# A change to a kernel

A Trainium2 kernel in raw Bass. Each change is traced through the code before it is run; then its result is given, and at the end why.

## The inputs

From the reference program:

~~~python
kernel_name = 'mk_rec_standalone_d1_rec_r8_e3acd2'
_drawn_inputs = setup_inputs
def setup_inputs(seed: int=0):
    np.random.seed(seed)
    _w = jnp.asarray
    def _rec_inputs():
        import jax
        import jax.numpy as jnp
        _rk = jax.random.key(seed)
        r_x0 = -0.000292821 + 1.00034 * jax.random.normal(jax.random.fold_in(_rk, 1), (512, 32, 64), jnp.float32)
        return r_x0
    r_x0 = _rec_inputs()
    def _L0_rec_setup():
        import jax, jax.numpy as jnp
        import numpy as np
        BATCH, FIELD, EMB = (256, 32, 64)
        LAYER_SIZES = [64, 64, 64]
        OUT_DIM = 1
        FINAL_DIM = sum(LAYER_SIZES)
        def _cin_layer(W, b, xk, x0):
            return jnp.einsum('ohm,bhd,bmd->bod', W, xk, x0) + b[None, :, None]
        key = jax.random.key(seed)
        ks = jax.random.split(key, 10)
        inp = {'x0': jax.random.normal(ks[0], (BATCH, FIELD, EMB), dtype=jnp.float32), 'W1': jax.random.normal(ks[1], (LAYER_SIZES[0], FIELD, FIELD), dtype=jnp.float32) * 0.05, 'b1': jax.random.normal(ks[2], (LAYER_SIZES[0],), dtype=jnp.float32) * 0.05, 'W2': jax.random.normal(ks[3], (LAYER_SIZES[1], LAYER_SIZES[0], FIELD), dtype=jnp.float32) * 0.05, 'b2': jax.random.normal(ks[4], (LAYER_SIZES[1],), dtype=jnp.float32) * 0.05, 'W3': jax.random.normal(ks[5], (LAYER_SIZES[2], LAYER_SIZES[1], FIELD), dtype=jnp.float32) * 0.05, 'b3': jax.random.normal(ks[6], (LAYER_SIZES[2],), dtype=jnp.float32) * 0.05, 'W_out': jax.random.normal(ks[7], (FINAL_DIM, OUT_DIM), dtype=jnp.float32) * 0.05, 'b_out': jax.random.normal(ks[8], (OUT_DIM,), dtype=jnp.float32) * 0.05}
        return inp
    _L0_rec_all = _L0_rec_setup()
    _L0_rec_in = {k: v for k, v in _L0_rec_all.items() if k in ('W1', 'b1', 'W2', 'b2', 'W3', 'b3', 'W_out', 'b_out')}
    del _L0_rec_all
    return {'r_x0': r_x0, 'L0_rec_W1': _L0_rec_in['W1'], 'L0_rec_b1': _L0_rec_in['b1'], 'L0_rec_W2': _L0_rec_in['W2'], 'L0_rec_b2': _L0_rec_in['b2'], 'L0_rec_W3': _L0_rec_in['W3'], 'L0_rec_b3': _L0_rec_in['b3'], 'L0_rec_W_out': _L0_rec_in['W_out'], 'L0_rec_b_out': _L0_rec_in['b_out']}
def setup_inputs(seed=0):
    import zlib
    import numpy as np
    out = dict(_drawn_inputs(seed))
    spreads = {}
    factors = {'L0_rec_b2': 6.441}
    for name, (base, spread) in spreads.items():
        noise = np.random.default_rng([zlib.crc32(name.encode()), seed]).standard_normal(out[name].shape)
        drawn = base * np.exp(spread * noise) if base else spread * noise
        out[name] = jnp.asarray(drawn.astype(out[name].dtype))
    for name, factor in factors.items():
        out[name] = (out[name] * factor).astype(out[name].dtype)
    return out
~~~

## The kernel

This version passes the check below.

~~~python
from contextlib import ExitStack
import numpy as np
import concourse.bass as bass
from concourse import mybir
F32 = mybir.dt.float32
F32R = mybir.dt.float32r
ALU = mybir.AluOpType
ACT = mybir.ActivationFunctionType
AX_X = mybir.AxisListType.X
P = 128
FIELDS = 32
UNITS = 64
QUADS = P // FIELDS
BASE = 8
CC, DD, AC, AD = range(4)
TILES = 4
BANK = 512
KINDS = 4
MIX, MIX_HALF, EXCESS_C, EXCESS_D = range(4)
SHARE = 0.5
def apart(t):
    return np.arange(1, QUADS + 1) + (QUADS if t == DD else 0)
def constants():
    row, col = np.arange(P)[:, None], np.arange(P)[None, :]
    is_x, is_square = row < 2 * FIELDS, col >= 2 * FIELDS
    def sums(index, fields, t):
        near = (index + BASE) % FIELDS == fields % FIELDS
        far = (index + BASE + apart(t)[index // FIELDS]) % FIELDS == fields % FIELDS
        return near | far
    first = np.where(row < 2 * FIELDS, sums(col, row, CC), sums(col, row, DD))
    rolls = np.concatenate([is_x & sums(col, row, t) for t in (CC, DD)] + [first], 1)
    excess = [-1.0 * (is_square & sums(row, col, t)) for t in (CC, DD)]
    unit = np.eye(UNITS)
    mix = np.block([[unit * SHARE, unit * SHARE], [unit / SHARE, -unit / SHARE]])
    turns = np.concatenate([mix, *excess], 1)
    g = np.arange(QUADS)[None, :]
    sign = np.where(row < UNITS, 0.25, -0.25)
    picks = [sign * (g == quad) for quad in range(QUADS)] + [row // FIELDS == g]
    return turns.astype(np.float32), rolls.astype(np.float32), np.concatenate(picks, 1).astype(np.float32)
def build(nc, x, W1, b1, W2, b2, W3, b3, W_out, b_out, turns_in, rolls_in, picks_in, y):
    BATCH, _, EMB = x.shape
    BJ = 16
    COLS = BJ * EMB
    HALVES = COLS // BANK
    GRANULES = BATCH // (QUADS * BJ)
    CHUNKS = GRANULES * QUADS
    MM = FIELDS * FIELDS
    HALF = FIELDS // 2
    WIDE = FIELDS + HALF
    with ExitStack() as ctx:
        def sb(name, shape, dt=F32):
            return ctx.enter_context(nc.sbuf_tensor(name, shape, dt))
        def sem(name):
            return ctx.enter_context(nc.semaphore(name))
        acc = ctx.enter_context(nc.psum_tensor("acc", [P, 4, BANK], F32))
        sums = ctx.enter_context(nc.psum_tensor("sums", [P, 2, HALVES, BANK], F32))
        sb("unused", [P, 480])
        x_all = sb("x_all", [P, GRANULES * COLS])
        x_rep = sb("x_rep", [P, QUADS, COLS])
        parts = sb("parts", [P, 2, KINDS, COLS])
        stack = sb("stack", [P, QUADS, COLS], F32R)
        z = sb("z", [P, 2, 2, COLS])
        z_hi = sb("z_hi", [P, 2, TILES, COLS], F32R)
        z_lo = sb("z_lo", [P, 2, TILES, COLS], F32R)
        uv = sb("uv", [P, 2, COLS])
        w_hi = sb("w_hi", [P, TILES, P], F32R)
        w_lo = sb("w_lo", [P, TILES, P], F32R)
        rolls = sb("rolls", [P, 2, P], F32R)
        low_hi = sb("low_hi", [P, P], F32R)
        low_lo = sb("low_lo", [P, P], F32R)
        uv_sum = sb("uv_sum", [P, QUADS, GRANULES * BJ])
        x_sum = sb("x_sum", [P, GRANULES * BJ])
        turns = sb("turns", [P, 4, P])
        rolls_f = sb("rolls_f", [P, 3 * P])
        picks = sb("picks", [P, QUADS + 1, QUADS])
        cols = sb("cols", [P, 8])
        w3_col = sb("w3_col", [P, 1])
        v_w2 = sb("v_w2", [P, WIDE + 1])
        v_rep = sb("v_rep", [UNITS, QUADS, FIELDS])
        low = sb("low", [P, KINDS, FIELDS])
        sym = sb("sym", [P, TILES * QUADS, FIELDS])
        eight = sb("eight", [P, FIELDS])
        w_sq = sb("w_sq", [P, 2, P])
        beta = sb("beta", [P, 2])
        beta_pick = sb("beta_pick", [P, QUADS])
        b23 = sb("b23", [P, P])
        w23 = sb("w23", [P, QUADS])
        y_sb = sb("y_sb", [P, QUADS])
        ROW = 2 * FIELDS
        setup = x_all[:, 3 * COLS:]
        wg = setup[:, 0:WIDE * ROW]
        w3_sb = setup[:, 3 * MM:4 * MM]
        w2_sb = setup[:, 4 * MM:5 * MM]
        w1_sb = z[0:UNITS, 1, 0, 0:MM].rearrange("p (r c) -> p r c", c=FIELDS)
        rows = wg.rearrange("p (r c) -> p r c", c=ROW)
        def pair_weights(base, distances, transposed):
            step = ROW if transposed else 1
            first = base * (ROW + 1) + distances.start * step
            return bass.AP(wg.tensor, wg.offset + first, [list(wg.ap[0]), [step, len(distances)], [ROW + 1, FIELDS]])
        w3_in = [sem(f"w3_in{half}") for half in range(2)]
        w2_in, w1_in = [sem(f"w2_in{half}") for half in range(2)], sem("w1_in")
        w3_col_in, w2_col_in, cols_late_in, rolls_in_sb = sem("w3_col_in"), sem("w2_col_in"), sem("cols_late_in"), sem("rolls_in_sb")
        low_zero, table_in, rolls_ready = sem("low_zero"), sem("table_in"), sem("rolls_ready")
        v_done, v_copied, v_copied_low, v_whole = sem("v_done"), sem("v_copied"), sem("v_copied_low"), sem("v_whole")
        g_done, g_copied, g_copied_low, long_g = sem("g_done"), sem("g_copied"), sem("g_copied_low"), sem("long_g")
        wide_h, sym_done, low_done = sem("wide_h"), sem("sym_done"), sem("low_done")
        mix_in, excess_in, half_ready = sem("mix_in"), sem("excess_in"), sem("half_ready")
        first_rolls_in, rolls_zero = sem("first_rolls_in"), sem("rolls_zero")
        linear_done, linear_done_low = sem("linear_done"), sem("linear_done_low")
        first_turned, rest_turned, sq_copied = sem("first_turned"), sem("rest_turned"), sem("sq_copied")
        low_turned, first_hi, rest_hi = sem("low_turned"), sem("first_hi"), sem("rest_hi")
        first_ready, rest_ready = sem("first_ready"), sem("rest_ready")
        low_hi_done, low_ready = sem("low_hi_done"), sem("low_ready")
        x0_in, x_in = sem("x0_in"), sem("x_in")
        x0_hi_done, x_hi_done, x_lo_done = sem("x0_hi_done"), sem("x_hi_done"), sem("x_lo_done")
        sq_done, sq_hi_done, sq_lo_done = sem("sq_done"), sem("sq_hi_done"), sem("sq_lo_done")
        stack_in = [sem(f"stack_in{g}") for g in range(QUADS)]
        rep_in = [sem(f"rep_in{g}") for g in range(QUADS)]
        c_rolled, d_rolled = sem("c_rolled"), sem("d_rolled")
        ac_done, ad_done = sem("ac_done"), sem("ad_done")
        cc_hi, cc_full, cc_lo = sem("cc_hi"), sem("cc_full"), sem("cc_lo")
        dd_hi, dd_full, dd_lo = sem("dd_hi"), sem("dd_full"), sem("dd_lo")
        ac_hi, ac_lo, ad_hi, ad_lo = sem("ac_hi"), sem("ac_lo"), sem("ad_hi"), sem("ad_lo")
        HI = {CC: cc_hi, DD: dd_hi, AC: ac_hi, AD: ad_hi}
        LO = {CC: cc_lo, DD: dd_lo, AC: ac_lo, AD: ad_lo}
        used = [sem(f"{name}_used") for name in ("cc", "dd", "ac", "ad")]
        stack_used, half_done = sem("stack_used"), sem("half_done")
        uv_ready, summed, x_summed = sem("uv_ready"), sem("summed"), sem("x_summed")
        beta_ready, tail_ready, y_done, y_ready, y_out = (
            sem("beta_ready"), sem("tail_ready"), sem("y_done"), sem("y_ready"), sem("y_out"))
        def over_granules(engine, body):
            body(0, 0, True)
            with engine.Fori(0, (GRANULES - 4) // 2) as pair:
                body(2 * pair + 1, 1, True)
                body(2 * pair + 2, 0, True)
            for G in range(GRANULES - 3, GRANULES):
                body(G, G % 2, G + 2 < GRANULES)
        def following(G, g):
            return (G, g + 1) if g < QUADS - 1 else (G + 1, 0)
        G_BANKS, G_FIELDS, SPAN = 4, FIELDS // 4, BANK * 4 // FIELDS
        g_psum = acc.rearrange("p a (b c) -> p a b c", c=SPAN)
        g_psum_low = sums.rearrange("p a h (b c) -> p (a h) b c", c=SPAN)
        up, down = slice(0, UNITS), slice(UNITS, P)
        def x_cols(G):
            return x_all[:, bass.ds(G * COLS, COLS)]
        def flat(t):
            return t.rearrange("p a b -> p (a b)")
        block = ctx.enter_context(nc.Block())
        @block.sync
        def _(sp):
            x_dram = x.rearrange("(G j g) m d -> G (g m) j d", j=BJ, g=QUADS)
            def load_x(G, landed):
                sp.dma_start(x_cols(G).rearrange("p (j d) -> p j d", d=EMB),
                             x_dram[bass.ds(G, 1)].rearrange("o p j d -> (o p) j d")).then_inc(landed, 16)
            def rep(G, g):
                for k in range(QUADS):
                    sp.dma_start(x_rep[FIELDS * k:FIELDS * (k + 1), g, :],
                                 x_all[FIELDS * g:FIELDS * (g + 1), bass.ds(G * COLS, COLS)]).then_inc(rep_in[g], 16)
            def stack_kinds(G, g, slot):
                for k in range(KINDS):
                    if g == 0:
                        if k == 0:
                            sp.wait_ge(*((x0_hi_done, 1) if isinstance(G, int) and G == 0 else (x_hi_done, G)))
                        else:
                            sp.wait_ge((x_lo_done, sq_hi_done, sq_lo_done)[k - 1], G + 1)
                        sp.nop(nofuse=True)
                    sp.dma_start(stack[FIELDS * k:FIELDS * (k + 1), g, :].bitcast(F32),
                                 parts[FIELDS * g:FIELDS * (g + 1), slot, k, :]).then_inc(stack_in[g], 16)
            w3_dram, w2_dram = W3.rearrange("o h m -> o (h m)"), W2.rearrange("o h m -> o (h m)")
            for half, some in enumerate((up, down)):
                sp.dma_start(w3_sb[some, :], w3_dram[:, half * MM:(half + 1) * MM]).then_inc(w3_in[half], 16)
            for half, some in enumerate((up, down)):
                sp.dma_start(w2_sb[some, :], w2_dram[:, half * MM:(half + 1) * MM]).then_inc(w2_in[half], 16)
            load_x(0, x0_in)
            sp.wait_ge(x0_in, 16)
            rep(0, 0)
            load_x(1, x_in)
            rep(0, 1)
            sp.dma_start(turns[:, EXCESS_C:, :].rearrange("p t c -> p (t c)"), turns_in[:, P:]).then_inc(excess_in, 16)
            sp.dma_start(rolls_f[up, 0:2 * P], rolls_in[up, 0:2 * P]).then_inc(rolls_in_sb, 16)
            rep(0, 2)
            stack_kinds(0, 0, 0)
            stack_kinds(0, 2, 0)
            rep(0, 3)
            stack_kinds(0, 1, 0)
            stack_kinds(0, 3, 0)
            def granule(G, slot, ahead):
                first, last = isinstance(G, int) and G == 0, isinstance(G, int) and G == GRANULES - 1
                if last:
                    return
                def next_rep(g):
                    sp.wait_ge(ad_done, QUADS * G + g + 1)
                    sp.nop(nofuse=True)
                    rep(G + 1, g)
                def next_stack(g):
                    sp.wait_ge(stack_used, QUADS * G + g + 1)
                    sp.nop(nofuse=True)
                    stack_kinds(G + 1, g, 1 - slot)
                sp.wait_ge(x_in, 16 * (G + 1))
                sp.nop(nofuse=True)
                if ahead:
                    load_x(G + 2, x_in)
                for g in range(QUADS):
                    next_rep(g)
                    next_stack(g)
            over_granules(sp, granule)
            sp.wait_ge(y_ready, 1)
            sp.dma_start(y.rearrange("(p g) o -> p (g o)", g=QUADS), y_sb[:]).then_inc(y_out, 16)
            sp.wait_ge(y_out, 16)
        @block.gpsimd
        def _(pool):
            pool.dma_start(picks[:].rearrange("p a b -> p (a b)"), picks_in).then_inc(cols_late_in, 16)
            pool.dma_start(cols[0:UNITS, 3:4], b2.rearrange("(p o) -> p o", o=1)).then_inc(cols_late_in, 16)
            pool.dma_start(cols[UNITS:P, 3:4], b3.rearrange("(p o) -> p o", o=1)).then_inc(cols_late_in, 16)
            pool.dma_start(cols[:, 4:5], W_out[UNITS:3 * UNITS, :]).then_inc(cols_late_in, 16)
            pool.dma_start(cols[:, 5:6], b_out.rearrange("(p o) -> p o", o=1).to_broadcast((P, 1))).then_inc(cols_late_in, 16)
            pool.dma_start(cols[0:UNITS, 0:1], b1.rearrange("(p o) -> p o", o=1)).then_inc(cols_late_in, 16)
            pool.dma_start(cols[UNITS:P, 0:1], W_out[0:UNITS, :]).then_inc(cols_late_in, 16)
            def x_low(G, slot):
                pool.wait_ge(x_hi_done, G)
                nc.gpsimd.tensor_tensor(parts[:, slot, 1, :].bitcast(F32R), x_cols(G), parts[:, slot, 0, :],
                                        ALU.subtract).then_inc(x_lo_done, 1)
            def sq_low(G, slot):
                pool.wait_ge(sq_done, G + 1)
                nc.gpsimd.tensor_tensor(parts[:, slot, 3, :].bitcast(F32R), parts[:, slot, 3, :], parts[:, slot, 2, :],
                                        ALU.subtract).then_inc(sq_lo_done, 1)
            def ad_high(n, s):
                pool.wait_ge(ad_done, n + 1)
                pool.wait_ge(used[AD], n - 1)
                pool.nop(nofuse=True)
                nc.gpsimd.tensor_copy(z_hi[:, s, AD, :], z[:, s, 1, :]).then_inc(ad_hi, 1)
            def low_of(n, s, t):
                pool.wait_ge(HI[t], n + 1)
                nc.gpsimd.tensor_tensor(z_lo[:, s, t, :], z[:, s, t - AC, :], z_hi[:, s, t, :].bitcast(F32),
                                        ALU.subtract).then_inc(LO[t], 1)
            def widen(rows_to, rows_from, cols_to, cols_from):
                nc.gpsimd.tensor_copy(rows[0:UNITS, rows_to, cols_to], w1_sb[:, rows_from, cols_from]).then_inc(wide_h, 1)
            pool.wait_ge(w1_in, 16)
            own, more = slice(0, FIELDS), slice(FIELDS, WIDE)
            for rows_to, rows_from in ((own, own), (more, slice(0, HALF))):
                widen(rows_to, rows_from, own, own)
                widen(rows_to, rows_from, more, slice(0, HALF))
            pool.wait_ge(x0_in, 16)
            nc.gpsimd.tensor_copy(parts[:, 0, 0, :].bitcast(F32R), x_cols(0)).then_inc(x0_hi_done, 1)
            pool.wait_ge(x0_hi_done, 1)
            nc.gpsimd.tensor_tensor(parts[:, 0, 1, :].bitcast(F32R), x_cols(0), parts[:, 0, 0, :],
                                    ALU.subtract).then_inc(x_lo_done, 1)
            pool.wait_ge(x_lo_done, 1)
            pool.wait_ge(g_copied, 2)
            pool.wait_ge(g_copied_low, 2)
            nc.gpsimd.tensor_copy(rows[down, FIELDS:WIDE, 0:WIDE], rows[down, 0:HALF, 0:WIDE]).then_inc(long_g, 1)
            pool.wait_ge(long_g, 1)
            pool.wait_ge(sym_done, 6)
            sq_low(0, 0)
            low_of(0, 0, AC)
            low_of(0, 0, AD)
            x_low(1, 1)
            def granule(G, slot, ahead):
                first, last = isinstance(G, int) and G == 0, isinstance(G, int) and G == GRANULES - 1
                for g in range(QUADS):
                    n, s = QUADS * G + g + 1, (g + 1) % 2
                    if last and g == QUADS - 1:
                        continue
                    low_of(n, s, AC)
                    if not (first and g < 2):
                        ad_high(n, s)
                    low_of(n, s, AD)
                    if first and g == 0:
                        sq_low(1, 1)
                    if g >= 2 and ahead:
                        (x_low, sq_low)[g - 2](G + 2, slot)
            over_granules(pool, granule)
        @block.scalar
        def _(act):
            for some in (up, down):
                act.dma_start(w3_col[some, :], W_out[2 * UNITS:3 * UNITS, :]).then_inc(w3_col_in, 16)
            act.dma_start(w1_sb.rearrange("p r c -> p (r c)"), W1.rearrange("o h m -> o (h m)")).then_inc(w1_in, 16)
            for some in (up, down):
                act.dma_start(v_w2[some, WIDE:WIDE + 1], W_out[UNITS:2 * UNITS, :]).then_inc(w2_col_in, 16)
            act.dma_start(rolls_f[:, 2 * P:], rolls_in[:, 2 * P:]).then_inc(first_rolls_in, 16)
            act.dma_start(turns[:, MIX, :], turns_in[:, 0:P]).then_inc(mix_in, 16)
            def ad_high(n, s, first):
                act.wait_ge(ad_done, n + 1)
                if not first:
                    act.wait_ge(used[AD], n - 1)
                nc.scalar.activation(z_hi[:, s, AD, :], z[:, s, 1, :], ACT.Copy).then_inc(ad_hi, 1)
            def x_high(G, slot):
                act.wait_ge(x_in, 16 * G)
                nc.scalar.activation(parts[:, slot, 0, :].bitcast(F32R), x_cols(G), ACT.Copy).then_inc(x_hi_done, 1)
            def square_high(G, slot):
                nc.scalar.activation(parts[:, slot, 2, :].bitcast(F32R), x_cols(G), ACT.Square).then_inc(sq_hi_done, 1)
            def square_full(G, slot):
                nc.scalar.activation(parts[:, slot, 3, :], x_cols(G), ACT.Square).then_inc(sq_done, 1)
            def squared(n, s, t, first):
                read, rounded, whole = (ac_done, cc_hi, cc_full) if t == CC else (ad_done, dd_hi, dd_full)
                act.wait_ge(read, n + 1)
                if not first:
                    act.wait_ge(used[t], n - 1)
                bank = flat(sums[:, t, :, :])
                nc.scalar.activation(z_hi[:, s, t, :], bank, ACT.Square).then_inc(rounded, 1)
                nc.scalar.activation(bank, bank, ACT.Square).then_inc(whole, 1)
            def ac_high(n, s, first):
                act.wait_ge(ac_done, n + 1)
                if not first:
                    act.wait_ge(used[AC], n - 1)
                nc.scalar.activation(z_hi[:, s, AC, :], z[:, s, 0, :], ACT.Copy).then_inc(ac_hi, 1)
            def uv_out(c, s, first):
                act.wait_ge(used[AD], c + 1)
                if not first:
                    act.wait_ge(summed, c - 1)
                nc.scalar.activation(uv[:, s, :], flat(acc[:, 2 * s:2 * s + 2, :]),
                                     ACT.Square, bias=beta[:, 1:2]).then_inc(uv_ready, 1)
            act.wait_ge(low_zero, 1)
            nc.scalar.activation(low[0:UNITS, 2:4, :], low[0:UNITS, 0:2, :], ACT.Square).then_inc(table_in, 1)
            act.wait_ge(mix_in, 16)
            nc.scalar.activation(turns[:, MIX_HALF, :], turns[:, MIX, :], ACT.Copy, scale=0.5).then_inc(half_ready, 1)
            act.wait_ge(v_done, 1)
            for at in (FIELDS, UNITS + FIELDS):
                some = slice(at, at + FIELDS)
                nc.scalar.activation(v_w2[some, 0:FIELDS], acc[FIELDS:UNITS, 1, 0:FIELDS], ACT.Copy).then_inc(v_copied_low, 1)
                nc.scalar.activation(v_w2[some, FIELDS:WIDE], acc[FIELDS:UNITS, 1, 0:HALF], ACT.Copy).then_inc(v_copied_low, 1)
            act.wait_ge(x0_in, 16)
            square_high(0, 0)
            def q_weights(bank):
                some = slice(UNITS, UNITS + FIELDS)
                act.wait_ge(g_done, bank + 1)
                nc.scalar.activation(rows[some, G_FIELDS * bank:G_FIELDS * (bank + 1), 0:WIDE],
                                     g_psum[some, bank, :, 0:WIDE], ACT.Copy).then_inc(g_copied, 1)
                nc.scalar.activation(low[some, 0:2, G_FIELDS * bank:G_FIELDS * (bank + 1)],
                                     g_psum[some, bank, :, WIDE].unsqueeze(1).to_broadcast((FIELDS, 2, G_FIELDS)),
                                     ACT.Copy).then_inc(linear_done, 1)
            square_full(0, 0)
            for bank in range(G_BANKS):
                q_weights(bank)
            act.wait_ge(c_rolled, 1)
            nc.scalar.activation(z_hi[:, 0, CC, :], flat(sums[:, CC, :, :]), ACT.Square).then_inc(cc_hi, 1)
            act.wait_ge(first_turned, 1)
            nc.scalar.activation(w_hi[:, CC, :], acc[:, 3, 0:P], ACT.Copy).then_inc(first_hi, 1)
            act.wait_ge(d_rolled, 1)
            nc.scalar.activation(z_hi[:, 0, DD, :], flat(sums[:, DD, :, :]), ACT.Square).then_inc(dd_hi, 1)
            act.wait_ge(rest_turned, 1)
            nc.scalar.activation(flat(w_hi[:, DD:, :]), acc[:, 2, P:], ACT.Copy).then_inc(rest_hi, 1)
            act.wait_ge(ac_done, 1)
            nc.scalar.activation(flat(sums[:, CC, :, :]), flat(sums[:, CC, :, :]), ACT.Square).then_inc(cc_full, 1)
            ac_high(0, 0, True)
            act.wait_ge(first_ready, 1)
            nc.scalar.activation(w_sq[:, CC, :], acc[:, 3, 0:P], ACT.Copy).then_inc(sq_copied, 1)
            act.wait_ge(rest_ready, 1)
            nc.scalar.activation(w_sq[:, DD, :], acc[:, 2, P:2 * P], ACT.Copy).then_inc(sq_copied, 1)
            act.wait_ge(table_in, 1)
            act.wait_ge(wide_h, 4)
            act.wait_ge(g_copied, G_BANKS)
            act.wait_ge(g_copied_low, G_BANKS)
            nc.scalar.activation(low[:, 2:4, :], pair_weights(0, range(0, 1), False).to_broadcast((P, 2, FIELDS)), ACT.Copy
                                 ).then_inc(low_done, 1)
            x_high(1, 1)
            act.wait_ge(ad_done, 1)
            ad_high(0, 0, True)
            nc.scalar.activation(flat(sums[:, DD, :, :]), flat(sums[:, DD, :, :]), ACT.Square).then_inc(dd_full, 1)
            act.wait_ge(rolls_in_sb, 16)
            nc.scalar.activation(rolls[up].rearrange("p t c -> p (t c)"), rolls_f[up, 0:2 * P], ACT.Copy).then_inc(rolls_ready, 1)
            act.wait_ge(v_copied, 4)
            act.wait_ge(v_copied_low, 4)
            nc.scalar.activation(v_rep[:], v_w2[up, 0:FIELDS].unsqueeze(1).to_broadcast((UNITS, QUADS, FIELDS)), ACT.Copy
                                 ).then_inc(v_whole, 1)
            square_high(1, 1)
            act.wait_ge(low_turned, 1)
            nc.scalar.activation(low_hi[:], acc[:, 3, 2 * P:3 * P], ACT.Copy).then_inc(low_hi_done, 1)
            nc.scalar.activation(beta[:], acc[:, 3, 3 * P:3 * P + 2], ACT.Copy).then_inc(beta_ready, 1)
            act.wait_ge(beta_ready, 1)
            def granule(G, slot, ahead):
                first, last = isinstance(G, int) and G == 0, isinstance(G, int) and G == GRANULES - 1
                for g in range(QUADS):
                    c = QUADS * G + g
                    n, s = c + 1, (g + 1) % 2
                    early = first and g == 0
                    more = not (last and g == QUADS - 1)
                    if more:
                        squared(n, s, CC, early)
                        ac_high(n, s, early)
                    if early:
                        square_full(1, 1)
                    if first and g < 2:
                        ad_high(n, s, early)
                    if not early:
                        uv_out(c - 1, s, first and g < 3)
                    if g == 3 and ahead:
                        square_full(G + 2, slot)
                    if more:
                        squared(n, s, DD, early)
                    if g == 2 and ahead:
                        for quad in range(QUADS):
                            act.wait_ge(stack_in[quad], 16 * KINDS * (G + 1))
                        x_high(G + 2, slot)
                        square_high(G + 2, slot)
            over_granules(act, granule)
            for h in range(HALVES):
                act.wait_ge(half_done, h + 1)
                if h == 0:
                    act.wait_ge(summed, CHUNKS - 2)
                nc.scalar.activation(uv[:, 1, h * BANK:(h + 1) * BANK], acc[:, 2 + h, :],
                                     ACT.Square, bias=beta[:, 1:2]).then_inc(uv_ready, 1)
        @block.vector
        def _(dve):
            def sum_x(G, g):
                if isinstance(G, int) and G == 0:
                    dve.wait_ge(x0_in, 16)
                else:
                    dve.wait_ge(x_in, 16 * G)
                some = BJ // QUADS
                nc.vector.tensor_reduce(x_sum[:, bass.ds(G * BJ + some * g, some)],
                                        x_all[:, bass.ds(G * COLS + some * EMB * g, some * EMB)].rearrange("p (j d) -> p j d", d=EMB),
                                        AX_X, ALU.add).then_inc(x_summed, 1)
            def product(n, N, ng, s, t, first):
                dve.wait_ge(c_rolled if t == AC else d_rolled, n + 1)
                if t == AC:
                    dve.wait_ge(rep_in[ng], 16 * QUADS * (N + 1))
                if not first:
                    dve.wait_ge(LO[t], n - 1)
                nc.vector.tensor_tensor(z[:, s, t - AC, :], flat(sums[:, t - AC, :, :]), x_rep[:, ng, :],
                                        ALU.mult).then_inc(ac_done if t == AC else ad_done, 1)
            def square_low(n, s, t):
                dve.wait_ge(cc_full if t == CC else dd_full, n + 1)
                nc.vector.tensor_tensor(z_lo[:, s, t, :], flat(sums[:, t, :, :]), z_hi[:, s, t, :].bitcast(F32),
                                        ALU.subtract).then_inc(LO[t], 1)
            def sum_uv(c, s, G, g):
                dve.wait_ge(uv_ready, c + 1)
                nc.vector.tensor_reduce(uv_sum[:, g, bass.ds(G * BJ, BJ)], uv[:, s, :].rearrange("p (j d) -> p j d", d=EMB),
                                        AX_X, ALU.add).then_inc(summed, 1)
            nc.vector.memset(low[0:UNITS, 0:2, :], 0.0).then_inc(low_zero, 1)
            nc.vector.memset(rolls[down].bitcast(F32), 0.0).then_inc(rolls_zero, 1)
            dve.wait_ge(v_done, 1)
            for at in (0, UNITS):
                some = slice(at, at + FIELDS)
                nc.vector.tensor_copy(v_w2[some, 0:FIELDS], acc[0:FIELDS, 0, 0:FIELDS]).then_inc(v_copied, 1)
                nc.vector.tensor_copy(v_w2[some, FIELDS:WIDE], acc[0:FIELDS, 0, 0:HALF]).then_inc(v_copied, 1)
            some = slice(UNITS + FIELDS, P)
            for bank in range(G_BANKS):
                dve.wait_ge(g_done, bank + 1)
                nc.vector.tensor_copy(rows[some, G_FIELDS * bank:G_FIELDS * (bank + 1), 0:WIDE],
                                      g_psum_low[some, bank, :, 0:WIDE]).then_inc(g_copied_low, 1)
                nc.vector.tensor_copy(low[some, 0:2, G_FIELDS * bank:G_FIELDS * (bank + 1)],
                                      g_psum_low[some, bank, :, WIDE].unsqueeze(1).to_broadcast((FIELDS, 2, G_FIELDS))
                                      ).then_inc(linear_done_low, 1)
            def both_orders(to, base, distances):
                nc.vector.tensor_tensor(to, pair_weights(base, distances, False), pair_weights(base, distances, True),
                                        ALU.add).then_inc(sym_done, 1)
            dve.wait_ge(wide_h, 4)
            dve.wait_ge(g_copied, G_BANKS)
            dve.wait_ge(g_copied_low, G_BANKS)
            dve.wait_ge(long_g, 1)
            both_orders(sym[:, 0:8, :], BASE, range(1, 9))
            both_orders(sym[:, 8:15, :], 0, range(9, 16))
            nc.vector.tensor_copy(sym[:, 15:16, :], pair_weights(0, range(16, 17), False)).then_inc(sym_done, 1)
            dve.wait_ge(sym_done, 3)
            nc.vector.tensor_reduce(eight[:], sym[:, 8:16, :].rearrange("p s i -> p i s"), AX_X, ALU.add).then_inc(sym_done, 1)
            dve.wait_ge(sym_done, 4)
            wrap = FIELDS - BASE
            nc.vector.tensor_tensor(sym[:, 7, 0:wrap], sym[:, 7, 0:wrap], eight[:, BASE:], ALU.subtract).then_inc(sym_done, 1)
            nc.vector.tensor_tensor(sym[:, 7, wrap:], sym[:, 7, wrap:], eight[:, 0:BASE], ALU.subtract).then_inc(sym_done, 1)
            dve.wait_ge(first_hi, 1)
            nc.vector.tensor_tensor(w_lo[:, CC, :], acc[:, 3, 0:P], w_hi[:, CC, :].bitcast(F32), ALU.subtract).then_inc(first_ready, 1)
            dve.wait_ge(cc_hi, 1)
            product(0, 0, 0, 0, AC, True)
            dve.wait_ge(rest_hi, 1)
            nc.vector.tensor_tensor(flat(w_lo[:, DD:, :]), acc[:, 2, P:], flat(w_hi[:, DD:, :]).bitcast(F32),
                                    ALU.subtract).then_inc(rest_ready, 1)
            square_low(0, 0, CC)
            dve.wait_ge(dd_hi, 1)
            product(0, 0, 0, 0, AD, True)
            def granule(G, slot, ahead):
                first, last = isinstance(G, int) and G == 0, isinstance(G, int) and G == GRANULES - 1
                for g in range(QUADS):
                    c, s = QUADS * G + g, g % 2
                    n, ns = c + 1, (g + 1) % 2
                    N, ng = following(G, g)
                    early = first and g == 0
                    more = not (last and g == QUADS - 1)
                    if more:
                        product(n, N, ng, ns, AC, early)
                    square_low(c, s, DD)
                    if early:
                        dve.wait_ge(low_hi_done, 1)
                        dve.wait_ge(beta_ready, 1)
                        nc.vector.tensor_tensor(low_lo[:], acc[:, 3, 2 * P:3 * P], low_hi[:].bitcast(F32), ALU.subtract
                                                ).then_inc(low_ready, 1)
                    if more:
                        square_low(n, ns, CC)
                        product(n, N, ng, ns, AD, early)
                    if not early:
                        sum_uv(c - 1, ns, G if g else G - 1, (g + 3) % 4)
                    if not more:
                        dve.wait_ge(cols_late_in, 7 * 16)
                        dve.wait_ge(beta_ready, 1)
                        nc.vector.tensor_scalar(beta_pick[:], picks[:, QUADS, :], beta[:, 0:1], None, ALU.mult).then_inc(tail_ready, 1)
                        nc.vector.tensor_copy(b23[:], cols[:, 3:4].to_broadcast((P, P))).then_inc(tail_ready, 1)
                        nc.vector.tensor_scalar(w23[:], cols[:, 4:5].to_broadcast((P, QUADS)), float(EMB), None, ALU.mult
                                                ).then_inc(tail_ready, 1)
                    sum_x(G, g)
            over_granules(dve, granule)
            for h in range(HALVES):
                dve.wait_ge(uv_ready, CHUNKS + h)
                at = (GRANULES - 1) * BJ + h * BJ // HALVES
                nc.vector.tensor_reduce(uv_sum[:, QUADS - 1, at:at + BJ // HALVES],
                                        uv[:, 1, h * BANK:(h + 1) * BANK].rearrange("p (j d) -> p j d", d=EMB),
                                        AX_X, ALU.add).then_inc(summed, 1)
            dve.wait_ge(y_done, 1)
            nc.vector.tensor_scalar(y_sb[:], sums[:, 1, 0, 0:QUADS], cols[:, 5:6], None, ALU.add).then_inc(y_ready, 1)
        @block.tensor
        def _(pe):
            def roll(n, G, g, t, first):
                pe.wait_ge(stack_in[g], 16 * KINDS * (G + 1))
                if not first:
                    pe.wait_ge(LO[t], n)
                for h in range(HALVES):
                    mm = nc.tensor.matmul(sums[:, t, h, :], rolls[:, t, :],
                                          stack[:, g, h * BANK:(h + 1) * BANK], start=True, stop=True)
                mm.then_inc(c_rolled if t == CC else d_rolled, 1)
            w3_v = w3_sb.rearrange("p (h m) -> p m h", m=FIELDS)
            w2_v = w2_sb.rearrange("p (h m) -> p m h", m=FIELDS)
            pe.wait_ge(w3_col_in, 32)
            for half in range(2):
                pe.wait_ge(w3_in[half], 16)
            for m in range(FIELDS):
                nc.tensor.matmul(acc[0:FIELDS, 0, m:m + 1], w3_v[up, m, :], w3_col[up, :], start=True, stop=True)
                mm = nc.tensor.matmul(acc[FIELDS:UNITS, 1, m:m + 1], w3_v[down, m, :], w3_col[down, :], start=True, stop=True)
            mm.then_inc(v_done, 1)
            pe.wait_ge(w2_col_in, 32)
            pe.wait_ge(v_copied, 4)
            pe.wait_ge(v_copied_low, 4)
            for half in range(2):
                pe.wait_ge(w2_in[half], 16)
            for bank in range(G_BANKS):
                for m in range(G_FIELDS * bank, G_FIELDS * (bank + 1)):
                    at = m % G_FIELDS
                    nc.tensor.matmul(g_psum[UNITS:UNITS + FIELDS, bank, at, 0:WIDE + 1], w2_v[up, m, :], v_w2[up, :],
                                     start=True, stop=True)
                    mm = nc.tensor.matmul(g_psum_low[UNITS + FIELDS:P, bank, at, 0:WIDE + 1], w2_v[down, m, :], v_w2[down, :],
                                          start=True, stop=True)
                mm.then_inc(g_done, 1)
            def first_roll(n, t):
                for h in range(HALVES):
                    k = HALVES * t + h
                    some = slice(FIELDS * k, FIELDS * (k + 1))
                    mm = nc.tensor.matmul(sums[:, t, h, :], rolls_f[some, 2 * P:], x_rep[some, n, h * BANK:(h + 1) * BANK],
                                          start=True, stop=True)
                mm.then_inc(c_rolled if t == CC else d_rolled, 1)
            pe.wait_ge(first_rolls_in, 16)
            pe.wait_ge(rep_in[0], 16 * QUADS)
            pe.wait_ge(linear_done_low, G_BANKS)
            pe.wait_ge(g_copied_low, G_BANKS)
            first_roll(0, CC)
            first_roll(0, DD)
            pe.wait_ge(half_ready, 1)
            def turn(to, t):
                return nc.tensor.matmul(to, sym[:, QUADS * t:QUADS * (t + 1), :].rearrange("p k i -> p (k i)"),
                                        turns[:, MIX_HALF if t in (CC, DD) else MIX, :], start=True, stop=True)
            pe.wait_ge(linear_done, G_BANKS)
            pe.wait_ge(g_copied, G_BANKS)
            pe.wait_ge(sym_done, 1)
            turn(acc[:, 3, 0:P], CC).then_inc(first_turned, 1)
            pe.wait_ge(sym_done, 6)
            for t in (DD, AC, AD):
                mm = turn(acc[:, 2, t * P:(t + 1) * P], t)
            mm.then_inc(rest_turned, 1)
            def turn_late():
                pe.wait_ge(excess_in, 16)
                pe.wait_ge(sq_copied, 2)
                pe.wait_ge(low_done, 1)
                pe.wait_ge(v_whole, 1)
                pe.wait_ge(cols_late_in, 7 * 16)
                nc.tensor.matmul(acc[:, 3, 3 * P:3 * P + 1], v_rep[:].rearrange("p g m -> p (g m)"), cols[0:UNITS, 3:4],
                                 start=True, stop=True)
                nc.tensor.matmul(acc[:, 3, 3 * P + 1:3 * P + 2], turns[:, MIX, :], cols[:, 0:1], start=True, stop=True)
                nc.tensor.matmul(acc[:, 3, 2 * P:3 * P], low[:].rearrange("p k m -> p (k m)"), turns[:, MIX, :], start=True, stop=False)
                nc.tensor.matmul(acc[:, 3, 2 * P:3 * P], turns[:, EXCESS_C, :], w_sq[:, CC, :], start=False, stop=False)
                nc.tensor.matmul(acc[:, 3, 2 * P:3 * P], turns[:, EXCESS_D, :], w_sq[:, DD, :], start=False, stop=True).then_inc(low_turned, 1)
            def granule(G, slot, ahead):
                first, last = isinstance(G, int) and G == 0, isinstance(G, int) and G == GRANULES - 1
                for g in range(QUADS):
                    c, s = QUADS * G + g, g % 2
                    N, ng = following(G, g)
                    early = first and g == 0
                    final = last and g == QUADS - 1
                    def out(h):
                        return acc[:, 2 * s + h, :]
                    def lows(start):
                        for h in range(HALVES):
                            cut = stack[:, g, h * BANK:(h + 1) * BANK]
                            nc.tensor.matmul(out(h), low_hi[:], cut, start=start, stop=False)
                            mm = nc.tensor.matmul(out(h), low_lo[:], cut, start=False, stop=False)
                        mm.then_inc(stack_used, 1)
                    def rounded(t, h, start):
                        cut = z_hi[:, s, t, h * BANK:(h + 1) * BANK]
                        nc.tensor.matmul(out(h), w_hi[:, t, :], cut, start=start, stop=False)
                        nc.tensor.matmul(out(h), w_lo[:, t, :], cut, start=False, stop=False)
                    def rest(t, h):
                        return nc.tensor.matmul(out(h), w_hi[:, t, :], z_lo[:, s, t, h * BANK:(h + 1) * BANK],
                                                start=False, stop=t == AD)
                    def all_rounded(t, start=False):
                        pe.wait_ge(HI[t], c + 1)
                        for h in range(HALVES):
                            rounded(t, h, start)
                    def all_rest(t):
                        pe.wait_ge(LO[t], c + 1)
                        for h in range(HALVES):
                            mm = rest(t, h)
                        mm.then_inc(used[t], 1)
                    def tile(t):
                        all_rounded(t)
                        all_rest(t)
                    if early:
                        pe.wait_ge(first_ready, 1)
                        all_rounded(CC, True)
                        pe.wait_ge(rest_ready, 1)
                        all_rounded(DD)
                        all_rounded(AC)
                        all_rest(CC)
                        pe.wait_ge(rep_in[1], 16 * QUADS)
                        first_roll(1, CC)
                        turn_late()
                        all_rest(AC)
                        all_rounded(AD)
                        all_rest(DD)
                        first_roll(1, DD)
                        pe.wait_ge(low_ready, 1)
                        pe.wait_ge(stack_in[0], 16 * KINDS)
                        lows(False)
                        all_rest(AD)
                        continue
                    late = first and g == 1
                    if late:
                        pe.wait_ge(rolls_zero, 1)
                        pe.wait_ge(rolls_ready, 1)
                    if not final:
                        roll(c + 1, N, ng, CC, False)
                    if late:
                        all_rounded(CC, True)
                        all_rest(CC)
                    else:
                        if not (first and g < 2):
                            pe.wait_ge(uv_ready, c - 1)
                        lows(True)
                        tile(CC)
                    tile(AC)
                    if not final:
                        roll(c + 1, N, ng, DD, False)
                    tile(DD)
                    if late:
                        pe.wait_ge(stack_in[1], 16 * KINDS)
                        lows(False)
                    if final:
                        pe.wait_ge(HI[AD], c + 1)
                        pe.wait_ge(LO[AD], c + 1)
                        for h in range(HALVES):
                            rounded(AD, h, False)
                            rest(AD, h).then_inc(half_done, 1)
                    else:
                        tile(AD)
            over_granules(pe, granule)
            pe.wait_ge(tail_ready, 3)
            pe.wait_ge(x_summed, CHUNKS)
            out = sums[:, 1, 0, 0:QUADS]
            nc.tensor.matmul(out, b23[:], w23[:], start=True, stop=False)
            nc.tensor.matmul(out, x_sum[:], beta_pick[:], start=False, stop=False)
            pe.wait_ge(summed, CHUNKS - 1)
            for g in range(QUADS - 1):
                nc.tensor.matmul(out, uv_sum[:, g, :], picks[:, g, :], start=False, stop=False)
            pe.wait_ge(summed, CHUNKS + 1)
            nc.tensor.matmul(out, uv_sum[:, QUADS - 1, :], picks[:, QUADS - 1, :], start=False, stop=True).then_inc(y_done, 1)
def kernel(r_x0, L0_rec_W1, L0_rec_b1, L0_rec_W2, L0_rec_b2, L0_rec_W3, L0_rec_b3, L0_rec_W_out, L0_rec_b_out):
    import concourse.bacc as bacc
    from concourse.bass_utils import run_bass_kernel_spmd
    names = ["x", "W1", "b1", "W2", "b2", "W3", "b3", "W_out", "b_out"]
    given = [r_x0, L0_rec_W1, L0_rec_b1, L0_rec_W2, L0_rec_b2, L0_rec_W3, L0_rec_b3, L0_rec_W_out, L0_rec_b_out]
    arrays = {n: np.ascontiguousarray(a) for n, a in zip(names, given)}
    arrays["turns_in"], arrays["rolls_in"], arrays["picks_in"] = constants()
    nc = bacc.Bacc("TRN2", target_bir_lowering=False, num_devices=1)
    args = [nc.dram_tensor(n, a.shape, mybir.dt.from_np(a.dtype), kind="ExternalInput").ap() for n, a in arrays.items()]
    y = nc.dram_tensor("y", (arrays["x"].shape[0], 1), F32, kind="ExternalOutput").ap()
    build(nc, *args, y)
    result = run_bass_kernel_spmd(nc, [arrays], core_ids=[0])
    return result.results[0]["y"]
~~~

## The check

Each version is built for the chip and then run in the instruction-level simulator with its race detector on. The run must end, and the outputs must be finite and agree with the reference within bounds. A version can fail by a data race, a semaphore race, a deadlock, NaN or inf, wrong values, a read of memory that it has not written, or a refusal by the build. The simulator fills memory that was never written with NaN and refuses most reads of bytes that still belong to an earlier tile. The race detector takes semaphore waits and drains, with what follows from them, as order. Queue order serves between TensorE's matmuls and transposes, except in the row-tile case below; on another engine it does not order a compute instruction's write after an earlier compute instruction's read, whatever the distance. It also counts as data races, when nothing orders them, two engines on one PSUM bank and 32-partition quadrant, reads included; two matmuls from different row tiles of one tiling mode into one bank and quadrant; and two Pool instructions in which different Q7 cores both read or both write the same 16 partitions, the cores being counted from each operand's start partition. A wait on an engine's compute instruction covers its earlier compute instructions. Most reads of SBUF or PSUM bytes last written under another tensor's name are refused, padding included.

## Change 1, to the kernel above

~~~diff
--- before.py
+++ after.py
@@ -177,7 +177,6 @@
             load_x(1, x_in)
             rep(0, 1)
             sp.dma_start(turns[:, EXCESS_C:, :].rearrange("p t c -> p (t c)"), turns_in[:, P:]).then_inc(excess_in, 16)
-            sp.dma_start(rolls_f[up, 0:2 * P], rolls_in[up, 0:2 * P]).then_inc(rolls_in_sb, 16)
             rep(0, 2)
             stack_kinds(0, 0, 0)
             stack_kinds(0, 2, 0)
@@ -190,6 +189,8 @@
                     return
                 def next_rep(g):
                     sp.wait_ge(ad_done, QUADS * G + g + 1)
+                    if first:
+                        sp.wait_ge(ad_hi, g + 1)
                     sp.nop(nofuse=True)
                     rep(G + 1, g)
                 def next_stack(g):
@@ -252,6 +253,8 @@
             pool.wait_ge(long_g, 1)
             pool.wait_ge(sym_done, 6)
             sq_low(0, 0)
+            pool.wait_ge(x_in, 16)
+            nc.gpsimd.tensor_copy(parts[:, 1, 0, :].bitcast(F32R), x_cols(1)).then_inc(x_hi_done, 1)
             low_of(0, 0, AC)
             low_of(0, 0, AD)
             x_low(1, 1)
@@ -265,7 +268,7 @@
                     if not (first and g < 2):
                         ad_high(n, s)
                     low_of(n, s, AD)
-                    if first and g == 0:
+                    if first and g == 1:
                         sq_low(1, 1)
                     if g >= 2 and ahead:
                         (x_low, sq_low)[g - 2](G + 2, slot)
@@ -279,11 +282,7 @@
                 act.dma_start(v_w2[some, WIDE:WIDE + 1], W_out[UNITS:2 * UNITS, :]).then_inc(w2_col_in, 16)
             act.dma_start(rolls_f[:, 2 * P:], rolls_in[:, 2 * P:]).then_inc(first_rolls_in, 16)
             act.dma_start(turns[:, MIX, :], turns_in[:, 0:P]).then_inc(mix_in, 16)
-            def ad_high(n, s, first):
-                act.wait_ge(ad_done, n + 1)
-                if not first:
-                    act.wait_ge(used[AD], n - 1)
-                nc.scalar.activation(z_hi[:, s, AD, :], z[:, s, 1, :], ACT.Copy).then_inc(ad_hi, 1)
+            act.dma_start(rolls_f[up, 0:2 * P], rolls_in[up, 0:2 * P]).then_inc(rolls_in_sb, 16)
             def x_high(G, slot):
                 act.wait_ge(x_in, 16 * G)
                 nc.scalar.activation(parts[:, slot, 0, :].bitcast(F32R), x_cols(G), ACT.Copy).then_inc(x_hi_done, 1)
@@ -312,8 +311,6 @@
                                      ACT.Square, bias=beta[:, 1:2]).then_inc(uv_ready, 1)
             act.wait_ge(low_zero, 1)
             nc.scalar.activation(low[0:UNITS, 2:4, :], low[0:UNITS, 0:2, :], ACT.Square).then_inc(table_in, 1)
-            act.wait_ge(mix_in, 16)
-            nc.scalar.activation(turns[:, MIX_HALF, :], turns[:, MIX, :], ACT.Copy, scale=0.5).then_inc(half_ready, 1)
             act.wait_ge(v_done, 1)
             for at in (FIELDS, UNITS + FIELDS):
                 some = slice(at, at + FIELDS)
@@ -330,14 +327,24 @@
                                      g_psum[some, bank, :, WIDE].unsqueeze(1).to_broadcast((FIELDS, 2, G_FIELDS)),
                                      ACT.Copy).then_inc(linear_done, 1)
             square_full(0, 0)
-            for bank in range(G_BANKS):
-                q_weights(bank)
+            q_weights(0)
+            act.wait_ge(mix_in, 16)
+            nc.scalar.activation(turns[:, MIX_HALF, :], turns[:, MIX, :], ACT.Copy, scale=0.5).then_inc(half_ready, 1)
+            q_weights(1)
+            act.wait_ge(v_copied, 4)
+            act.wait_ge(v_copied_low, 4)
+            nc.scalar.activation(v_rep[:], v_w2[up, 0:FIELDS].unsqueeze(1).to_broadcast((UNITS, QUADS, FIELDS)), ACT.Copy
+                                 ).then_inc(v_whole, 1)
+            q_weights(2)
+            act.wait_ge(rolls_in_sb, 16)
+            nc.scalar.activation(rolls[up].rearrange("p t c -> p (t c)"), rolls_f[up, 0:2 * P], ACT.Copy).then_inc(rolls_ready, 1)
+            q_weights(3)
             act.wait_ge(c_rolled, 1)
             nc.scalar.activation(z_hi[:, 0, CC, :], flat(sums[:, CC, :, :]), ACT.Square).then_inc(cc_hi, 1)
+            act.wait_ge(d_rolled, 1)
+            nc.scalar.activation(z_hi[:, 0, DD, :], flat(sums[:, DD, :, :]), ACT.Square).then_inc(dd_hi, 1)
             act.wait_ge(first_turned, 1)
             nc.scalar.activation(w_hi[:, CC, :], acc[:, 3, 0:P], ACT.Copy).then_inc(first_hi, 1)
-            act.wait_ge(d_rolled, 1)
-            nc.scalar.activation(z_hi[:, 0, DD, :], flat(sums[:, DD, :, :]), ACT.Square).then_inc(dd_hi, 1)
             act.wait_ge(rest_turned, 1)
             nc.scalar.activation(flat(w_hi[:, DD:, :]), acc[:, 2, P:], ACT.Copy).then_inc(rest_hi, 1)
             act.wait_ge(ac_done, 1)
@@ -353,21 +360,15 @@
             act.wait_ge(g_copied_low, G_BANKS)
             nc.scalar.activation(low[:, 2:4, :], pair_weights(0, range(0, 1), False).to_broadcast((P, 2, FIELDS)), ACT.Copy
                                  ).then_inc(low_done, 1)
-            x_high(1, 1)
             act.wait_ge(ad_done, 1)
-            ad_high(0, 0, True)
+            nc.scalar.activation(z_hi[:, 0, AD, :], z[:, 0, 1, :], ACT.Copy).then_inc(ad_hi, 1)
             nc.scalar.activation(flat(sums[:, DD, :, :]), flat(sums[:, DD, :, :]), ACT.Square).then_inc(dd_full, 1)
-            act.wait_ge(rolls_in_sb, 16)
-            nc.scalar.activation(rolls[up].rearrange("p t c -> p (t c)"), rolls_f[up, 0:2 * P], ACT.Copy).then_inc(rolls_ready, 1)
-            act.wait_ge(v_copied, 4)
-            act.wait_ge(v_copied_low, 4)
-            nc.scalar.activation(v_rep[:], v_w2[up, 0:FIELDS].unsqueeze(1).to_broadcast((UNITS, QUADS, FIELDS)), ACT.Copy
-                                 ).then_inc(v_whole, 1)
-            square_high(1, 1)
             act.wait_ge(low_turned, 1)
             nc.scalar.activation(low_hi[:], acc[:, 3, 2 * P:3 * P], ACT.Copy).then_inc(low_hi_done, 1)
             nc.scalar.activation(beta[:], acc[:, 3, 3 * P:3 * P + 2], ACT.Copy).then_inc(beta_ready, 1)
             act.wait_ge(beta_ready, 1)
+            act.wait_ge(x_in, 16)
+            square_high(1, 1)
             def granule(G, slot, ahead):
                 first, last = isinstance(G, int) and G == 0, isinstance(G, int) and G == GRANULES - 1
                 for g in range(QUADS):
@@ -378,14 +379,14 @@
                     if more:
                         squared(n, s, CC, early)
                         ac_high(n, s, early)
-                    if early:
+                    if first and g == 1:
                         square_full(1, 1)
-                    if first and g < 2:
-                        ad_high(n, s, early)
                     if not early:
                         uv_out(c - 1, s, first and g < 3)
                     if g == 3 and ahead:
                         square_full(G + 2, slot)
+                    if first and g < 2:
+                        act.wait_ge(ad_hi, n + 1)
                     if more:
                         squared(n, s, DD, early)
                     if g == 2 and ahead:
@@ -411,7 +412,7 @@
                 nc.vector.tensor_reduce(x_sum[:, bass.ds(G * BJ + some * g, some)],
                                         x_all[:, bass.ds(G * COLS + some * EMB * g, some * EMB)].rearrange("p (j d) -> p j d", d=EMB),
                                         AX_X, ALU.add).then_inc(x_summed, 1)
-            def product(n, N, ng, s, t, first):
+            def product(n, N, ng, s, t, first, rounded=False):
                 dve.wait_ge(c_rolled if t == AC else d_rolled, n + 1)
                 if t == AC:
                     dve.wait_ge(rep_in[ng], 16 * QUADS * (N + 1))
@@ -419,6 +420,10 @@
                     dve.wait_ge(LO[t], n - 1)
                 nc.vector.tensor_tensor(z[:, s, t - AC, :], flat(sums[:, t - AC, :, :]), x_rep[:, ng, :],
                                         ALU.mult).then_inc(ac_done if t == AC else ad_done, 1)
+                if rounded:
+                    if n > 1:
+                        dve.wait_ge(used[AD], n - 1)
+                    nc.vector.tensor_tensor(z_hi[:, s, AD, :], flat(sums[:, DD, :, :]), x_rep[:, ng, :], ALU.mult).then_inc(ad_hi, 1)
             def square_low(n, s, t):
                 dve.wait_ge(cc_full if t == CC else dd_full, n + 1)
                 nc.vector.tensor_tensor(z_lo[:, s, t, :], flat(sums[:, t, :, :]), z_hi[:, s, t, :].bitcast(F32),
@@ -486,7 +491,7 @@
                                                 ).then_inc(low_ready, 1)
                     if more:
                         square_low(n, ns, CC)
-                        product(n, N, ng, ns, AD, early)
+                        product(n, N, ng, ns, AD, early, first and g < 2)
                     if not early:
                         sum_uv(c - 1, ns, G if g else G - 1, (g + 3) % 4)
                     if not more:
@@ -547,10 +552,10 @@
                 mm.then_inc(c_rolled if t == CC else d_rolled, 1)
             pe.wait_ge(first_rolls_in, 16)
             pe.wait_ge(rep_in[0], 16 * QUADS)
-            pe.wait_ge(linear_done_low, G_BANKS)
-            pe.wait_ge(g_copied_low, G_BANKS)
-            first_roll(0, CC)
-            first_roll(0, DD)
+            for t in (CC, DD):
+                pe.wait_ge(linear_done_low, HALVES * (t + 1))
+                pe.wait_ge(g_copied_low, HALVES * (t + 1))
+                first_roll(0, t)
             pe.wait_ge(half_ready, 1)
             def turn(to, t):
                 return nc.tensor.matmul(to, sym[:, QUADS * t:QUADS * (t + 1), :].rearrange("p k i -> p (k i)"),
~~~

### Trace

1. The diff, in order.
 - sync: the `rolls_f[up, 0:2 * P]` load leaves this queue. `next_rep` in granule 0 also waits `ad_hi >= g + 1`.
 - gpsimd: new `x_in >= 16` wait and a copy into `parts[:, 1, 0, :]` with `x_hi_done`. `sq_low(1, 1)` moves from g=0 to g=1.
 - scalar: gains the `rolls_f` load. `ad_high` is removed and only n=0 stays, inline. `half_ready`, `v_whole` and `rolls_ready` move among the `q_weights` calls. `dd_hi` precedes `first_hi`. `x_high(1, 1)` is dropped, `square_high(1, 1)` is later, `square_full(1, 1)` is at g=1, and `ad_hi >= n + 1` is waited before `squared(DD)` for g<2.
 - vector: `product` may write `z_hi[:, s, AD]` directly, for n=1 and 2.
 - tensor: `first_roll(0, t)` waits for 2, then 4, of the low copies.

2. The increments of `ad_hi` now come from act (n=0), dve (n=1, 2) and pool (n>=3). Can they swap? The dve one for n=1 follows `square_low(0, 0, DD)`, which waits `dd_full >= 1`, and act raises `dd_full` after its `ad_hi`. A wait on an act compute instruction covers its earlier compute ones, so value 1 is always act's. For pool n=3, `low_of(2, s, AD)` before it waits `ad_hi >= 3`. Values 1, 2, 3, 4 come in one order, so no threshold can be met by another increment.

3. Second read of `sums[:, DD]` by dve. Act must not read or overwrite those banks meanwhile, since two engines on one bank and quadrant count as a race. At g=0 act executes `squared(1, CC)`, `ac_high`, then waits `ad_hi >= 2`, then `squared(1, DD)`. At g=1 the value is 3. Between them act touches only CC banks, `z`, `parts`, and `acc` through `uv_out(0)`. PE rewrites DD with `roll(3, DD)` after `LO[DD] >= 3`, raised by `square_low(2, DD)`, later on dve than the second product. For n=3 `rounded` is False in dve (g=2), and act has no wait: the counts agree.

4. Buffers of the new write. For n=1, `z_hi[:, 1, AD]` has no earlier user. For n=2, slot 0 was read by PE (n=0) and pool `low_of(0)`. Dve waits `LO[AD] >= 1` and `used[AD] >= 1`, covering both. The AD `z_lo` slot 0 is rewritten by pool for n=2 after `ad_hi >= 3`, which inherits `used[AD] >= 1`. Pool n=3 writes slot 1 after `used[AD] >= 2`. In `z`, product n=3 overwrites slot 1 after `LO[AD] >= 2`, and nobody else reads n=1's AD `z`. The operands are one PSUM and one SBUF input; the Trainium skill's PSUM page allows at most one tensor input from PSUM. The output is SBUF F32R, like `z_lo` already is. `z` and `z_hi` form the same product, so the low part stays a true remainder.

5. `x_rep` is read once more by dve, at ng=1 and 2. `rep(1, 1)` waits `ad_done >= 2` and `ad_hi >= 2`; `rep(1, 2)` waits 3 and 3. `ad_done` alone would miss the second read; the new line covers it. At g=3, `ad_hi >= 4` comes from pool at its g=2, needing `used[AD] >= 2`, which does not depend on `rep(1, 3)`.

6. `x_hi_done`: pool raises 1, act raises 2 at granule 0, g=2. Is act's ordered later? Act's `uv_out(0)` waits `used[AD] >= 1`, PE raised that after `LO[AD] >= 1`, and pool raised that after the copy. So act's increment follows. Sync's `stack_kinds(1, 0, 1)` waits `x_hi_done >= 1`, pool's own. `x_low(1, 1)` has `pool.wait_ge(x_hi_done, 1)`, which orders pool's write before its read. The input `x_cols(1)` is covered by `x_in >= 16`: `load_x(2)` is issued only after sync saw 16, so it cannot lend increments. Act has its own `x_in` wait before `square_high(1, 1)`.

7. `sq_low(1, 1)` at pool g=1 waits `sq_done >= 2`, raised by act at g=1 after `ac_high(2)`. That needs `ac_done >= 3` and `used[AC] >= 1`, neither behind pool's g=1 end. Its inputs, kinds 2 and 3, are both from act in order. Sync's stack DMAs for granule 1 wait `sq_lo_done >= 2`; the first consumer is `roll(4, ...)` at PE g=3. No cycle.

8. Act's new wait `ad_hi >= 2` at g=0: dve needs `low_hi_done` and `beta_ready` (before the granule), `cc_full >= 2` (just before on act), and `d_rolled >= 2`. PE reaches `first_roll(1, DD)` after `LO[DD] >= 1`, `LO[AC] >= 1` and `HI[AD] >= 1`, all available. At g=1, act's `uv_out(0)` and dve's `used[AD] >= 1` both need PE's g=0 AD rest: `low_ready`, `stack_in[0]`, `LO[AD] >= 1`. Neither waits on g=1. Dve's n=2 also needs `d_rolled >= 3`, after `LO[DD] >= 2`, from `square_low(1, DD)`, fed by act's g=0 `squared(1, DD)`. It closes.

9. Early PE roll. `g_psum_low` maps banks 0, 1 to `sums[:, CC]` and 2, 3 to DD. For t=CC the waits are 2 and 2, so banks 0 and 1 are read out; dve then reads banks 2, 3 while PE writes 0, 1. For DD both are 4. The four row tiles write four different banks. Correct.

10. Setup order on act. `mix_in` and `rolls_in_sb` belong to DMAs act issued earlier. `v_rep` still waits for all of `v_copied` and `v_copied_low`. `q_weights` needs only `g_done`, independent of `half_ready`. Waiting `d_rolled` before `first_turned` is safe: PE issues `first_roll(0, DD)` before the turn, and it needs only dve copies. Dve reads CC banks while act reads DD, different banks; it waits `dd_hi` before product AD. The wait `x_in` delay keeps `square_high(1, 1)` ahead of any need.

11. `load_x(3)` overwrites `setup` in granule 1. Sync has then passed `stack_used >= 1`, after PE's `turn_late` with `low_done`, so the weight reads are finished. Bank 3 of `acc` is rewritten at PE g=1 after `low_ready`, which dve raised after `low_hi_done` and `beta_ready`.

12. Forecast: every place closes. The riskiest access is dve's second read of `sums[:, DD]` and `x_rep`; `act.wait_ge(ad_hi, n + 1)` and `sp.wait_ge(ad_hi, g + 1)` close it. A pass is expected.

Verdict before the run: it passes the check (chance of passing: 90 in 100).

### Result

The version passed the check. It also gave the right result on a Trainium2 chip.

## Why change 1 passed

A near version failed with a data race:

~~~text
RaceCondition: Single-core race (core 0)
READ(z) without proper synchronization with prior op WRITE(z) which is DVE instruction #31, but this READ is only synchronized with DVE instructions through #30.
Prior Instruction I-1336 : DVE TensorTensor out=[dt.float32@z_set+3072:[[4096, 128], [1, 1024]]] in=[dt.float32@sums_set+1024:[[2048, 128], [1, 1024]], dt.float32@x_rep_set+1024:[[4096, 128], [1, 1024]]] op=AluOpType.mult  update:S[ad_done]++1
[cut]
~~~

From that version to this one:

~~~diff
--- before.py
+++ after.py
@@ -190,4 +190,6 @@
                 def next_rep(g):
                     sp.wait_ge(ad_done, QUADS * G + g + 1)
+                    if first:
+                        sp.wait_ge(ad_hi, g + 1)
                     sp.nop(nofuse=True)
                     rep(G + 1, g)
@@ -417,10 +419,10 @@
                 if not first:
                     dve.wait_ge(LO[t], n - 1)
-                if t == AD and rounded:
+                nc.vector.tensor_tensor(z[:, s, t - AC, :], flat(sums[:, t - AC, :, :]), x_rep[:, ng, :],
+                                        ALU.mult).then_inc(ac_done if t == AC else ad_done, 1)
+                if rounded:
                     if n > 1:
                         dve.wait_ge(used[AD], n - 1)
                     nc.vector.tensor_tensor(z_hi[:, s, AD, :], flat(sums[:, DD, :, :]), x_rep[:, ng, :], ALU.mult).then_inc(ad_hi, 1)
-                nc.vector.tensor_tensor(z[:, s, t - AC, :], flat(sums[:, t - AC, :, :]), x_rep[:, ng, :],
-                                        ALU.mult).then_inc(ac_done if t == AC else ad_done, 1)
             def square_low(n, s, t):
                 dve.wait_ge(cc_full if t == CC else dd_full, n + 1)
~~~

The easiest break is Pool's `low_of(n, s, AD)`. It waits only `HI[AD]`, which is `ad_hi`, and then reads both `z_hi[:, s, AD, :]` and `z[:, s, 1, :]`. For n=1 and n=2 the vector engine now raises `ad_hi` itself, so the increment must also vouch for `z`. It does, because `product` issues the `z` multiply (`ad_done`) first and the `z_hi` multiply (`ad_hi`) second. The check's rule decides the case: a wait on an engine's compute instruction covers its earlier compute instructions.

The near version issued the `z_hi` multiply first. Its message shows a write at `z_set+3072`, which is slot 1, AD, with `x_rep_set+1024`, so n=1. The read was synchronized through DVE instruction #30 while the `z` write is #31. The reader is not named; likely it is Pool's `low_of(1, 1, AD)`.

The new order moves the last read of `x_rep` and of `sums[:, DD]` behind `ad_done`. `sp.wait_ge(ad_hi, g + 1)` therefore guards `rep(1, 1)` and `rep(1, 2)`, whose slots the second multiply reads. On the scalar queue `act.wait_ge(ad_hi, n + 1)` stands before `squared(n, s, DD, early)`. A version with the new order but without the sync wait is not run. The chip gave the right result for this version.

The trace in hindsight. The forecast was right. Steps 3 to 5 carried it through the second read of `sums[:, DD]` and `x_rep`. No step asked what orders Pool's read of `z` behind `ad_hi`; step 4 treated only its overwrite, so the risk that the near version met was left unexamined.

Step 3 is false in "touches only CC banks, `z`, `parts`, and `acc`": `squared` and `ac_high` also write `z_hi`, `uv_out` writes `uv`, and `squared(1, DD)` lies between the waits for 2 and 3.

Step 10 is false in "it needs only dve copies": `first_roll(0, DD)` also stands behind `first_rolls_in` at 16 and `rep_in[0]` at 64. Its overlap "Dve reads CC banks while act reads DD" does not occur at the `dd_hi` read either: dve waits `first_hi` before its first read of the CC products, and act now raises `first_hi` after `dd_hi`.

The pass settles the absence of a deadlock from the added `ad_hi` waits.

To carry over. When one producer instruction becomes two compute instructions of one engine with separate semaphores, list each reader's waits and check that an increment it waits on comes from the later of the instructions whose bytes it reads, or from a later compute instruction of that engine. Check too that whoever overwrites the producers' inputs waits for the last of them.
